# A change to a kernel

A Trainium2 kernel in raw Bass. Each change is traced through the code before it is run; then its result is given, and at the end why.

## The inputs

From the reference program:

~~~python
kernel_name = 'mk_xattn_seq_d2_seqx_r2_5af85a'
~~~

The reference program's inputs, by name, type and shape:

~~~text
x: float32 [16, 256, 512]
ctx_1024: float32 [16, 256, 512]
L0_xattn_ln1_g: float32 [512]
L0_xattn_ln1_b: float32 [512]
L0_xattn_ln2_g: float32 [512]
L0_xattn_ln2_b: float32 [512]
L0_xattn_ln3_g: float32 [512]
L0_xattn_ln3_b: float32 [512]
L0_xattn_a1_wq: float32 [512, 512]
L0_xattn_a1_wk: float32 [512, 512]
L0_xattn_a1_wv: float32 [512, 512]
L0_xattn_a1_wo: float32 [512, 512]
L0_xattn_a1_bo: float32 [512]
L0_xattn_a2_wq: float32 [512, 512]
L0_xattn_a2_wk: float32 [512, 512]
L0_xattn_a2_wv: float32 [512, 512]
L0_xattn_a2_wo: float32 [512, 512]
L0_xattn_a2_bo: float32 [512]
L0_xattn_ff_w1: float32 [512, 4096]
L0_xattn_ff_b1: float32 [4096]
L0_xattn_ff_w2: float32 [2048, 512]
L0_xattn_ff_b2: float32 [512]
L0_xattn_d_q1: float32 [1]
L0_xattn_d_k1: float32 [1]
L0_xattn_d_v1: float32 [1]
L0_xattn_d_w1: float32 [1]
L0_xattn_d_q2: float32 [1]
L0_xattn_d_k2: float32 [1]
L0_xattn_d_v2: float32 [1]
L0_xattn_d_w2: float32 [1]
L1_xattn_ln1_w: float32 [512]
L1_xattn_ln1_b: float32 [512]
L1_xattn_ln2_w: float32 [512]
L1_xattn_ln2_b: float32 [512]
L1_xattn_Wq: float32 [512, 512]
L1_xattn_bq: float32 [512]
L1_xattn_Wk: float32 [512, 512]
L1_xattn_bk: float32 [512]
L1_xattn_Wv: float32 [512, 512]
L1_xattn_bv: float32 [512]
~~~

## The kernel

This version passes the check below. Parts that the changes do not touch are left out, as marked.

~~~python
from contextlib import ExitStack
import concourse.bass as bass
from concourse import mybir
P = 128
ALU = mybir.AluOpType
ACT = mybir.ActivationFunctionType
F32 = mybir.dt.float32
BF16 = mybir.dt.bfloat16
F32R = mybir.dt.float32r
AX_X = mybir.AxisListType.X
B, TOK, D = 16, 256, 512
TT = TOK // P
KC = D // P
# ... lines 14 to 17 left out
GROUPS = H0 // 2
# ... lines 19 to 23 left out
NAMES = ["x", "ctx_1024"] + ["L0_xattn_" + n for n in (
    "ln1_g", "ln1_b", "ln2_g", "ln2_b", "ln3_g", "ln3_b", "a1_wq", "a1_wk", "a1_wv", "a1_wo", "a1_bo",
    "a2_wq", "a2_wk", "a2_wv", "a2_wo", "a2_bo", "ff_w1", "ff_b1", "ff_w2", "ff_b2",
    "d_q1", "d_k1", "d_v1", "d_w1", "d_q2", "d_k2", "d_v2", "d_w2")] + ["L1_xattn_" + n for n in (
    "ln1_w", "ln1_b", "ln2_w", "ln2_b", "Wq", "bq", "Wk", "bk", "Wv", "bv")]
def build(nc, t, out):
    ctx = ExitStack()
    def sb(stack, name, shape, dt=F32):
        return stack.enter_context(nc.sbuf_tensor(name, shape, dt))
    def ps(stack, name, shape, dt=F32):
        return stack.enter_context(nc.psum_tensor(name, shape, dt))
    def sem(name):
        return ctx.enter_context(nc.semaphore(name))
    with ctx:
# ... lines 38 to 51 left out
        cols = {n: sb(ctx, "c_" + n, [P, KC]) for n in
# ... lines 53 to 56 left out
        rows = {n: sb(ctx, "r_" + n, [P, D]) for n in ("ff_b2", "bv")}
        deltas = sb(ctx, "deltas", [P, 8])
        inv = sb(ctx, "inv", [P, 8])
        qk = sb(ctx, "qk", [P, 2])
# ... lines 61 to 68 stand in the diff
        consts_set = sem("consts_set")
        products_ready = sem("products_ready")
# ... lines 71 to 84 left out
        def w_view(w):
            return w.rearrange("(k p) n -> p k n", p=P)
# ... lines 87 to 101 left out
        def ln_xhat(dve, s, src, dst, n):
            dve.wait_ge(s["rstd_done"], n + 1)
            for j in range(TT):
                nc.vector.tensor_scalar(dst[:, j, :], src[:, j, :], mv[:, j, 0:1], rstd[:, j:j + 1],
                                        ALU.subtract, ALU.mult).then_inc(s["xhat_done"], 1)
# ... lines 107 to 113 left out
        def by_channel(bank, w, xT, j):
            for c in range(2):
                m = 2 * j + c
                for k in range(KC):
                    last = nc.tensor.matmul(bank[:, c * TOK:(c + 1) * TOK], w[:, k, m * P:(m + 1) * P], xT[:, k, :],
                                            start=(k == 0), stop=(k == KC - 1))
            return last
        def by_token(bank, w, xT, j):
# ... lines 122 to 127 stand in the diff
                k = 2 * j + c
                last = nc.scalar.activation(dst[:, k, :], bank[:, c * TOK:(c + 1) * TOK], ACT.Identity,
                                            bias=b[:, k:k + 1], scale=g[:, k:k + 1])
            last.then_inc(done, 1)
        def affine_dve(dst, bank, j, g, b, done):
            for c in range(2):
                k = 2 * j + c
                last = nc.vector.tensor_scalar(dst[:, k, :], bank[:, c * TOK:(c + 1) * TOK], g[:, k:k + 1],
                                               b[:, k:k + 1], ALU.mult, ALU.add)
            last.then_inc(done, 1)
# ... lines 138 to 148 left out
        ORDER = {
# ... lines 150 to 156 left out
        ROUNDS = B - 3
# ... lines 158 to 161 left out
        def before(stage, b, name, j):
            bank = bank_of(stage, name, j)
            n = fills_of(stage, bank).index((name, j))
            if stage != "first":
                n += len(fills_of("first", bank))
                n += len(fills_of("loop", bank)) * (b if stage == "loop" else ROUNDS)
            if stage == "last":
                n += len(fills_of("peeled", bank))
            return n
        QUANTISED = ("q1", "k1", "v1", "q2", "k2", "v2")
        def kind_of(name):
            return name.split("@")[0]
        def quantised_before(stage, b, name, j):
            def those(s):
                return [f for f in ORDER[s] if kind_of(f[0]) in QUANTISED]
# ... lines 177 to 192 left out
        def phase2(stage, b, n, fills, o_stage=None):
            if stage == "loop":
                base = 18 + 12 * b
            elif stage == "peeled":
                base = 18 + 12 * ROUNDS
            else:
                base = 18 + 12 * (ROUNDS + 1) + (6 if b == B - 1 else 0)
            return Phase(1, n, stage, b, fills, (base - 4, base - 2), base,
                         (stage, b, "o2" if isinstance(b, int) and b == B - 1 else "o1", 1))
# ... lines 202 to 207 stand in the diff
        P_Z = phase2("last", B - 1, 31, {})
        def round_phases(stage, b):
            two_ = phase2(stage, b, 2 * b + 2, PHASE2_FILLS)
            fills = PHASE1_FILLS if stage == "loop" else without(PHASE1_FILLS, "hT")
            one_ = phase1(stage, b, 2 * b + 3, fills)
            if stage == "loop":
                prev = Phase(0, 2 * b + 1, "loop", b - 1, PHASE1_FILLS, None, 18 + 12 * b - 6, one_.o_fill)
            else:
                prev = phase1("loop", b - 1, 2 * b + 1, PHASE1_FILLS)
# ... lines 217 to 223 stand in the diff
            x_bo = sb(one, "x_bo", [P, TT, D])
# ... lines 225 to 232 stand in the diff
            vQ = [sb(one, f"vQ{i}", [P, TT, D], BF16) for i in range(2)]
            shifted = sb(one, "shifted", [P, 2, D])
            e = sb(one, "e", [P, 2, 4, TOK])
            pq = sb(one, "pq", [P, 2, 4, TOK], BF16)
            pT = sb(one, "pT", [P, 2, 2, TT, TOK], BF16)
# ... lines 238 to 243 left out
            qk_scale4 = sb(one, "qk_scale4", [P, 2, 4])
            delta_w4 = sb(one, "delta_w4", [P, 2, 4])
            S = [ps(one, f"S{i}", [P, 2, 2, TOK]) for i in range(2)]
            T = ps(one, "T", [P, 2, TT, TOK], BF16)
# ... lines 248 to 253 stand in the diff
            x1_bo_done = sem("x1_bo_done")
            x2_stored = sem("x2_stored")
            pj_filled = [sem(f"pj_filled{i}") for i in range(2)]
            pj_emptied = [sem(f"pj_emptied{i}") for i in range(2)]
# ... lines 258 to 266 left out
            prob_quantised = sem("prob_quantised")
            prob_transposed = sem("prob_transposed")
# ... lines 269 to 274 stand in the diff
                eng.wait_ge(pj_emptied[bank_of(where[0], *where[2:])], before(*where) + 1)
            def ln_x1(b):
# ... lines 277 to 282 stand in the diff
                bank = bank_of(stage, name, j)
                n = before(*where)
                if not (isinstance(n, int) and n == 0):
                    pe.wait_ge(pj_emptied[bank], n)
                if kind == "hT" or kind == "h2T":
                    seq = {"hT@0": 0, "hT@1": 1, "hT": b + 3, "h2T": b + 1}[name]
                    m = 0 if name == "hT@0" else (1 if name == "hT@1" else (ln_x(seq) if kind == "hT" else ln_x1(seq)))
                    pe.wait_ge(ln["xhat_done"], TT * (m + 1))
                    ins = transpose_chunks(PJ[bank], xhat, j)
                elif kind == "ctxT":
                    seq = 0 if stage == "first" else b + 1
                    pe.wait_ge(ctx_loaded, 16 * (seq + 1))
                    ins = transpose_chunks(PJ[bank], ctx_in, j)
                elif kind in ("o1", "o2"):
# ... lines 297 to 300 left out
                    elif stage == "last":
                        done = 30 if kind == "o1" else 31
                    else:
# ... lines 304 to 329 stand in the diff
                if not (isinstance(ph.n, int) and ph.n == 0 and g < 2):
                    pe.wait_ge(exp_done, 4 * (ph.group(g) - 1))
                for i in range(2):
                    h = 2 * g + i
                    r = DH0 * (h % 4)
                    for qt in range(TT):
                        ins = nc.tensor.matmul(S[g % 2][:, i, qt, :],
                                               qT[ph.a][r:r + DH0, h // 4, qt * P:(qt + 1) * P],
                                               kT[ph.a][r:r + DH0, h // 4, :], start=True, stop=True)
                ins.then_inc(scores_done, 1)
            def pe_transpose_probs(pe, ph, g):
# ... lines 341 to 344 left out
                for i in range(2):
                    for qt in range(TT):
                        for kc in range(TT):
                            ins = nc.tensor.transpose(T[:, i, kc, qt * P:(qt + 1) * P],
                                                      pq[:, g % 2, 2 * i + qt, kc * P:(kc + 1) * P], ident16[:])
                ins.then_inc(prob_transposed, 1)
            def pe_pv(pe, ph, g):
# ... lines 352 to 354 left out
                if g % (GROUPS // 2) == 0 and not (isinstance(ph.n, int) and ph.n == 0 and g == 0):
                    pe.wait_ge(oT_done, 2 * ph.n + g // (GROUPS // 2))
                for i in range(2):
                    h = 2 * g + i
                    r = DH0 * (h % 4)
                    for kc in range(TT):
                        ins = nc.tensor.matmul(O[r:r + DH0, (h // 4) % 2, :],
                                               vQ[ph.a][:, kc, h * DH0:(h + 1) * DH0],
                                               pT[:, g % 2, i, kc, :], start=(kc == 0), stop=(kc == TT - 1))
                ins.then_inc(pv_done, 1)
            def pe_phase(pe, ph, prev, nxt):
                for g in range(GROUPS):
# ... lines 367 to 370 left out
                    fills = ph.steps(g)
# ... lines 372 to 390 left out
            def act_shift(act, where):
                stage, b, name, j = where
                bank = bank_of(stage, name, j)
                wait_filled(act, where)
                n = quantised_before(*where)
                if not (isinstance(n, int) and n < 2):
                    act.wait_ge(quantised, n - 1)
# ... lines 398 to 412 stand in the diff
                act.wait_ge(bias_done, n + 1)
                if not (isinstance(n, int) and n < 2):
                    act.wait_ge(prob_quantised, n - 1)
                for i in range(4):
                    nc.scalar.activation(e[:, s, i, :], S[s][:, i // 2, i % 2, :], ACT.Exp, bias=bias[:, s, i:i + 1],
                                         scale=qk_scale[:, ph.a:ph.a + 1],
                                         accum_out=sums[:, s, i:i + 1]).then_inc(exp_done, 1)
            def act_pT(act, ph, g):
                n = ph.group(g)
                act.wait_ge(prob_transposed, n + 1)
                if not (isinstance(n, int) and n < 2):
                    act.wait_ge(pv_done, n - 1)
                nc.scalar.copy(pT[:, g % 2], T[:]).then_inc(pT_done, 1)
            def act_oT(act, ph, half):
                act.wait_ge(pv_done, ph.group((half + 1) * GROUPS // 2))
                if half == 0 and ph.o_fill:
                    wait_filled(act, ph.o_fill)
                nc.scalar.activation(oT[:, 2 * half:2 * half + 2, :], O[:], ACT.Copy,
                                     scale=wv_scale[:, ph.a:ph.a + 1]).then_inc(oT_done, 1)
            def late(ph, prev, g):
                p, s = (ph, g - 1) if g else (prev, GROUPS - 1)
                if p is None:
                    return []
                return [at(p.stage, p.b, n, j) for n, j in p.steps(s) if kind_of(n) not in ("hT", "h2T", "ctxT")]
            def transposed(ph, g, j):
                return [at(ph.stage, ph.b, n, i) for n, i in ph.steps(g)
# ... lines 439 to 444 stand in the diff
                    if g == 7:
                        act_oT(act, ph, 0)
                    if g == 3 and prev:
                        act_oT(act, prev, 1)
# ... lines 449 to 461 left out
            def dve_quantise(dve, where):
                stage, b, name, j = where
                n = quantised_before(*where)
                bank = bank_of(stage, name, j)
# ... lines 466 to 468 left out
                dst = DEST[kind_of(name)]
                dst = dst[:, j, :] if name[0] == "v" else dst[:, 2 * j:2 * j + 2, :].rearrange("p c n -> p (c n)")
                dve.wait_ge(clipped, n + 1)
# ... lines 472 to 484 stand in the diff
                                        ALU.max, negate=True).then_inc(max_done, 1)
            def dve_probs(dve, ph, g):
# ... lines 487 to 497 left out
                nc.vector.tensor_scalar(pq[:, s], e[:, s], ROUND, ROUND, ALU.add,
                                        ALU.subtract).then_inc(prob_quantised, 1)
            def dve_residual(dve, where):
# ... lines 501 to 514 left out
                nc.vector.tensor_tensor(dst[:, j, :], PJ[j][:], src[:, j, :], ALU.add).then_inc(pj_emptied[j], 1)
            def dve_ln_x1(dve, stage, b, m):
                for j in range(TT):
                    wait_emptied(dve, (stage, b, "o1", j))
# ... lines 519 to 524 stand in the diff
                        dve_max(dve, nxt, 0)
                    for where in transposed(ph, g, 1):
# ... lines 527 to 533 left out
                    if ("o1", 1) in ph.steps(5):
# ... lines 535 to 538 left out
                    if ("hT", 1) in ph.steps(7):
# ... lines 540 to 542 left out
                        if g == 5:
                            ln_xhat(dve, ln, x_in, xhat, ln_x(ph.b + 3))
            def dve_drain(dve, ph):
                dve_probs(dve, ph, GROUPS - 1)
                for where in late(None, ph, 0):
                    dve_quantise(dve, where)
            def pool_bias(pool, ph, g):
                pool.wait_ge(max_done, ph.group(g) + 1)
                nc.gpsimd.tensor_tensor(bias[:, g % 2, :], negmax[:, g % 2, :], qk_scale4[:, ph.a, :],
                                        ALU.mult).then_inc(bias_done, 1)
            def pool_dsum(pool, ph, g):
                pool.wait_ge(exp_done, 4 * (ph.group(g) + 1))
                nc.gpsimd.tensor_tensor(dsum[:, g % 2, :], sums[:, g % 2, :], delta_w4[:, ph.a, :],
                                        ALU.mult).then_inc(dsum_done, 1)
            def pool_x_bo(pool, b):
                pool.wait_ge(x_loaded, 16 * (b + 1))
                for j in range(TT):
                    ins = nc.gpsimd.tensor_tensor(x_bo[:, j, :], x_in[:, j, :], rows["a1_bo"][:], ALU.add)
                ins.then_inc(x_bo_done, 1)
            def pool_x1_bo(pool, b):
                pool.wait_ge(x2_stored, 16 * b + 1)
# ... lines 564 to 575 stand in the diff
                    if g == 6 and ("o1", 1) in ph.steps(5):
                        ln_rstd(pool, ln, ln_x1(ph.b + 1))
                        if ph.stage != "last":
                            for j in range(TT):
                                wait_emptied(pool, (ph.stage, ph.b, "o1", j))
                            pool_x_bo(pool, ph.b + 2)
                    if g == 3 and ("hT", 1) in ph.steps(7):
# ... lines 583 to 587 left out
            TAIL = [("last", B - 2, n, j) for g in range(GROUPS)
                    for n, j in without(PHASE1_FILLS, "hT", "o2").get(g, [])]
            with nc.Block() as block:
                @block.sync
# ... lines 592 to 602 stand in the diff
                    wait_filled(sp, ("first", 0, "ctxT", 1))
                    sp.dma_start(ctx_in[:], ctx_v[1]).then_inc(ctx_loaded, 16)
                    sp.wait_ge(ln["xhat_done"], 2 * TT)
                    sp.wait_ge(x_bo_done, 2)
                    sp.dma_start(x_in[:], x_v[2]).then_inc(x_loaded, 16)
                    def store(stage, b, name="o2"):
                        for j in range(TT):
                            wait_emptied(sp, (stage, b, name, j))
                        sp.dma_start(mid[B - 1 if name == "o2@15" else b], x2[:]).then_inc(x2_stored, 16)
                    with sp.Fori(0, ROUNDS) as b:
                        sp.wait_ge(x_bo_done, b + 3)
                        sp.dma_start(x_in[:], x_v[b + 3]).then_inc(x_loaded, 16)
                        wait_filled(sp, ("loop", b, "ctxT", 1))
                        sp.dma_start(ctx_in[:], ctx_v[b + 2]).then_inc(ctx_loaded, 16)
                        store("loop", b)
                    wait_filled(sp, ("peeled", ROUNDS, "ctxT", 1))
# ... lines 619 to 624 left out
                def _(pool):
# ... lines 626 to 629 left out
                    nc.gpsimd.memset(neghalf[:], -0.5).then_inc(consts_set, 1)
                    nc.gpsimd.memset(credit[:], 0.0).then_inc(x2_stored, 1)
# ... lines 632 to 637 stand in the diff
                    pool_bias(pool, P_A, 0)
                    pool_phase(pool, P_A, None)
                    ln_rstd(pool, ln, 1)
# ... lines 641 to 646 stand in the diff
                    pool_phase(pool, P_B, two_)
                    with pool.Fori(0, ROUNDS) as b:
                        prev, two_, one_ = round_phases("loop", b)
                        pool_phase(pool, two_, one_)
                        pool_phase(pool, one_, phase2("loop", b + 1, 2 * b + 4, {}))
                    prev, two_, one_ = round_phases("peeled", ROUNDS)
# ... lines 653 to 658 stand in the diff
                @block.vector
                def _(dve):
# ... lines 661 to 668 left out
                    for a in range(2):
                        d = 4 * a
                        nc.vector.tensor_tensor(qk[:, a:a + 1], deltas[:, d:d + 1], deltas[:, d + 1:d + 2],
                                                ALU.mult).then_inc(products_ready, 1)
                        nc.vector.tensor_tensor(wv_scale[:, a:a + 1], deltas[:, d + 2:d + 3], deltas[:, d + 3:d + 4],
                                                ALU.mult).then_inc(scales_ready, 1)
# ... lines 675 to 677 left out
                    nc.vector.tensor_scalar(qk_scale[:], qk[:], SCALE0, None, ALU.mult).then_inc(scales_ready, 1)
                    nc.vector.tensor_scalar(bq_scaled[:], cols["bq"][:], SCALE1, None, ALU.mult).then_inc(
                        scales_ready, 1)
                    dve.wait_ge(scales_ready, 8)
                    for a in range(2):
# ... lines 683 to 688 stand in the diff
                    dve_phase(dve, P_A, None, None)
                    dve.wait_ge(x_loaded, 32)
                    ln_stats(dve, ln, x_in, 1)
                    dve_probs(dve, P_A, GROUPS - 1)
                    ln_xhat(dve, ln, x_in, xhat, 1)
                    for j in range(TT):
                        dve_residual(dve, ("first", 0, "o1", j))
                    dve_transposed(dve, ("first", 0, "hT@1", 1))
                    dve_ln_x1(dve, "first", 0, 2)
                    for where in HEAVY1:
                        dve_quantise(dve, where)
                    ln_xhat(dve, ln, x1, xhat, 2)
                    prev, two_, one_ = round_phases("loop", 0)
                    dve_max(dve, P_B, 0)
                    dve_phase(dve, P_B, None, two_)
                    with dve.Fori(0, ROUNDS) as b:
                        prev, two_, one_ = round_phases("loop", b)
                        dve_phase(dve, two_, prev, one_)
                        dve_phase(dve, one_, two_, phase2("loop", b + 1, 2 * b + 4, {}))
                    prev, two_, one_ = round_phases("peeled", ROUNDS)
# ... lines 709 to 724 left out
                @block.scalar
                def _(act):
# ... lines 727 to 732 stand in the diff
                    act_drain(act, P_A)
                    act_transposed(act, ("first", 0, "hT@1", 0))
# ... lines 735 to 737 left out
                    with act.Fori(0, ROUNDS) as b:
                        prev, two_, one_ = round_phases("loop", b)
                        act_phase(act, two_, prev)
                        act_phase(act, one_, two_)
                    prev, two_, one_ = round_phases("peeled", ROUNDS)
# ... lines 743 to 754 left out
                def _(pe):
# ... lines 756 to 763 left out
                    pe_drain(pe, P_A)
                    for name in ("o1", "hT@1"):
                        for j in range(2):
                            pe_fill(pe, ("first", 0, name, j))
                    for where in HEAVY1:
                        pe_fill(pe, where)
# ... lines 770 to 776 stand in the diff
                        pe_phase(pe, one_, two_, phase2("loop", b + 1, 2 * b + 4, {}))
                    prev, two_, one_ = round_phases("peeled", ROUNDS)
                    pe_phase(pe, two_, prev, one_)
# ... lines 780 to 787 left out
                    pe_phase(pe, P_Z, None, None)
                    pe_drain(pe, P_Z)
# ... lines 790 to 799 stand in the diff
            late_w_loaded = sem("late_w_loaded")
            for half in range(2):
              attends = half == 1
              tag = "AB"[half]
              with ExitStack() as two:
                up = sb(two, "up" + tag, [P, HC, 2, KC, 2, P], F32R)
                down = sb(two, "down" + tag, [P, HC, 2, D], F32R)
                stage = sb(two, "stage" + tag, [P, 3, 1024])
# ... lines 808 to 813 left out
                base = sb(two, "base" + tag, [P, TT, D])
# ... lines 815 to 833 left out
                AG = [ps(two, f"AG{i}{tag}", [P, 512]) for i in range(2)]
                Y = [ps(two, f"Y{i}{tag}", [P, 512]) for i in range(2)]
# ... lines 836 to 839 left out
                ln4 = ln_sems("ln" + tag)
                up_staged = [sem(f"up_staged{i}{tag}") for i in range(2)]
                down_staged = [sem(f"down_staged{i}{tag}") for i in range(2)]
                w_high_done = sem("w_high_done" + tag)
                w_low_done = sem("w_low_done" + tag)
# ... lines 845 to 885 left out
                def pe_project(pe, b, name, j, last=False):
# ... lines 887 to 889 left out
                    if name == "v":
                        ins = by_token(AG[j], w2["Wv"], cT, j)
                    else:
                        ins = by_channel(AG[j], w2["W" + name], h4T if name == "q" else cT, j)
                    ins.then_inc(ag_filled[j], 1)
                def pe_up(pe, b, f):
                    j = f % 2
                    pe.wait_ge(ag_emptied[j], fill2(b, f // 2))
                    if isinstance(b, int) and b == 0:
                        pe.wait_ge(w_low_done, 2 * (f + 1))
                    for g in range(2):
                        for k in range(KC):
                            ins = split_matmul(AG[j][:, g * TOK:(g + 1) * TOK], lambda l: up[:, f, l, k, g, :],
                                               lambda r: h3_parts[:, r, k, :], k == 0, k == KC - 1)
                    ins.then_inc(ag_filled[j], 1)
                def pe_down(pe, b, f):
# ... lines 906 to 908 left out
                    for tt in range(TT):
                        ins = split_matmul(Y[tt][:], lambda l: mid_parts[:, f % 2, l, tt * P:(tt + 1) * P],
                                           lambda r: down[:, f, r, :], f == 0, f == HC - 1)
                    ins.then_inc(down_done, 1)
                def pe_scores4(pe, b, h):
# ... lines 914 to 920 left out
                    for qt in range(TT):
                        ins = nc.tensor.matmul(S4[:, qt, :], q4T[r:r + DH1, h // 2, qt * P:(qt + 1) * P],
                                               k4T[r:r + DH1, h // 2, :], start=True, stop=True)
                    ins.then_inc(scores4_done, 1)
                def pe_transpose4(pe, b, h):
# ... lines 926 to 929 left out
                    for qt in range(TT):
                        for kc in range(TT):
                            ins = nc.tensor.transpose(T4[:, kc, qt * P:(qt + 1) * P],
                                                      e4[:, h % 2, qt, kc * P:(kc + 1) * P], ident[:])
                    ins.then_inc(probs4_transposed, 1)
                def pe_pv4(pe, b, h):
                    n = H1 * b + h
                    pe.wait_ge(p4T_done, n + 1)
                    for qt in range(TT):
                        for kc in range(TT):
                            ins = nc.tensor.matmul(O4[qt][:, h * DH1:(h + 1) * DH1],
# ... lines 941 to 943 left out
                    ins.then_inc(pv4_done, 1)
# ... lines 945 to 986 left out
                def act_weights_high(act, f):
                    act.wait_ge(up_staged[f % 2], 32 * (f // 2 + 1))
                    nc.scalar.copy(up[:, f, 0].rearrange("p k g n -> p g k n"), stage_up[:, f % 2]).then_inc(
                        w_high_done, 1)
                    act.wait_ge(down_staged[f % 2], 16 * (f // 2 + 1))
                    nc.scalar.copy(down[:, f, 0, :], stage_down[:, f % 2, :]).then_inc(w_high_done, 1)
                def act_post(act, b, name, last=False):
# ... lines 994 to 1001 left out
                    if name == "v":
                        nc.scalar.copy(v4[:, 0, :], AG[0][:]).then_inc(ag_emptied[0], 1)
                    else:
                        for c in range(2):
                            if name == "q":
                                ins = nc.scalar.activation(q4T[:, c, :], AG[0][:, c * TOK:(c + 1) * TOK],
# ... lines 1008 to 1011 left out
                        ins.then_inc(ag_emptied[0], 1)
                def act_h3_high(act, b):
# ... lines 1014 to 1018 left out
                    nc.scalar.copy(h3_parts[:, 0, 0:2, :], h3T[:, 0:2, :]).then_inc(h3_high_done, 1)
# ... lines 1020 to 1032 left out
                def act_p4T(act, b, h):
# ... lines 1034 to 1036 left out
                    nc.scalar.copy(p4T[:, h % 2], T4).then_inc(p4T_done, 1)
# ... lines 1038 to 1060 left out
                def dve_weights_low(dve, f):
                    dve.wait_ge(w_high_done, 2 * (f + 1))
                    nc.vector.tensor_tensor(up[:, f, 1].rearrange("p k g n -> p g k n"), stage_up[:, f % 2],
                                            up[:, f, 0].rearrange("p k g n -> p g k n"), ALU.subtract).then_inc(
                        w_low_done, 1)
                    nc.vector.tensor_tensor(down[:, f, 1, :], stage_down[:, f % 2, :], down[:, f, 0, :],
                                            ALU.subtract).then_inc(w_low_done, 1)
                def dve_post(dve, b, name, last=False):
# ... lines 1069 to 1078 left out
                    else:
# ... lines 1080 to 1086 left out
                        ins.then_inc(ag_emptied[1], 1)
                def dve_h3_parts(dve, b):
# ... lines 1089 to 1095 left out
                    nc.vector.tensor_tensor(h3_parts[:, 1, 2:4, :], h3T[:, 2:4, :], h3_parts[:, 0, 2:4, :],
                                            ALU.subtract).then_inc(h3_low_done, 1)
                def dve_gated(dve, b, f):
# ... lines 1099 to 1103 left out
                    nc.vector.scalar_tensor_tensor(out=mid_act[:, f % 2, :], in0=AG[f % 2][:, 0:TOK],
                                                   scalar=ff_b1[:, c:c + 1], in1=gate[:, f % 2, :], op0=ALU.add,
                                                   op1=ALU.mult).then_inc(mid_done, 1)
# ... lines 1107 to 1115 left out
                def dve_result(dve, b):
# ... lines 1117 to 1122 left out
                    for qt in range(TT):
                        nc.vector.tensor_tensor(res[:, qt, :].rearrange("p (h d) -> p h d", h=H1),
                                                O4[qt][:].rearrange("p (h d) -> p h d", h=H1),
                                                rsum4[:, qt, :].unsqueeze(2).to_broadcast([P, H1, DH1]),
                                                ALU.mult).then_inc(normed, 1)
# ... lines 1128 to 1363 left out
~~~

## The check

Each version is built for the chip and then run in the instruction-level simulator with its race detector on. The run must end, and the outputs must be finite and agree with the reference within bounds. A version can fail by a data race, a semaphore race, a deadlock, NaN or inf, wrong values, a read of memory that it has not written, or a refusal by the build. The simulator fills memory that was never written with NaN and refuses most reads of bytes that still belong to an earlier tile.

## Change 1, to the kernel above

~~~diff
--- before.py
+++ after.py
@@ -29,7 +29,10 @@
 def build(nc, t, out):
     ctx = ExitStack()
     def sb(stack, name, shape, dt=F32):
-        return stack.enter_context(nc.sbuf_tensor(name, shape, dt))
+        h = nc.sbuf_tensor(name, shape, dt)
+        r_ = stack.enter_context(h)
+        print("ALLOC", name, shape, [getattr(r_, q, None) for q in ("base","addr","offset","address","base_addr")])
+        return r_
     def ps(stack, name, shape, dt=F32):
         return stack.enter_context(nc.psum_tensor(name, shape, dt))
     def sem(name):
@@ -61,8 +64,6 @@
         qk_scale = sb(ctx, "qk_scale", [P, 2])
         wv_scale = sb(ctx, "wv_scale", [P, 2])
         consts_loaded = sem("consts_loaded")
-        attn_w_loaded = {n: sem(f"loaded_{n}") for n in
-                         ("a1_wq", "a1_wk", "a1_wv", "a1_wo", "a2_wq", "a2_wk", "a2_wv", "a2_wo")}
         ident_zeroed = sem("ident_zeroed")
         ident_ready = sem("ident_ready")
         ident16_ready = sem("ident16_ready")
@@ -122,6 +123,22 @@
             for k in range(KC):
                 last = nc.tensor.matmul(bank[:], xT[:, k, j * P:(j + 1) * P], w[:, k, :],
                                         start=(k == 0), stop=(k == KC - 1))
+            return last
+        def split_matmul(acc, lhs, rhs, start, stop):
+            for i, (l, r) in enumerate(((0, 0), (0, 1), (1, 0))):
+                last = nc.tensor.matmul(acc, lhs(l), rhs(r), start=(start and i == 0), stop=(stop and i == 2))
+            return last
+        def by_channel_split(bank, w, xT, j):
+            for c in range(2):
+                m = 2 * j + c
+                for k in range(KC):
+                    last = split_matmul(bank[:, c * TOK:(c + 1) * TOK], lambda l: w[:, l, k, m * P:(m + 1) * P],
+                                        lambda r: xT[:, r, k, :], k == 0, k == KC - 1)
+            return last
+        def by_token_split(bank, w, xT, j):
+            for k in range(KC):
+                last = split_matmul(bank[:], lambda l: xT[:, l, k, j * P:(j + 1) * P], lambda r: w[:, r, k, :],
+                                    k == 0, k == KC - 1)
             return last
         def affine_act(dst, bank, j, g, b, done):
             for c in range(2):
@@ -202,6 +219,24 @@
         def phase1(stage, b, n, fills):
             base = 18 + 12 * (b if stage == "loop" else ROUNDS)
             return Phase(0, n, stage, b, fills, (base + 3, base + 4), base + 6, (stage, b, "o2", 1))
+        TURNED = ("hT", "h2T", "ctxT")
+        def turned_before(stage, b, name, j, kinds=TURNED):
+            def those(s, fills=None):
+                return [f[0] for f in (ORDER[s] if fills is None else fills)
+                        if f[1] == 0 and kind_of(f[0]) in TURNED]
+            n = 0
+            if stage != "first":
+                n += len(those("first")) + len(those("loop")) * (b if stage == "loop" else ROUNDS)
+            if stage == "last":
+                n += len(those("peeled"))
+            here = those(stage, ORDER[stage][:ORDER[stage].index((name, j))])
+            while here and kind_of(here[-1]) not in kinds:
+                here.pop()
+            return n + len(here)
+        WEIGHTS = ("a1_wq", "a1_wk", "a1_wv", "a1_wo", "a2_wk", "a2_wq", "a2_wv", "a2_wo")
+        W_CHUNKS = len(WEIGHTS) * KC
+        STAGES = 2 * TT
+        FIRST_CHUNKS = 3 * KC
         P_A = Phase(0, 0, "first", 0, {7: both("ctxT")}, (3, 4), 6)
         P_B = Phase(0, 1, "first", -1, FIRST_FILLS, (9, 10), 12, ("first", 0, "o1", 1))
         P_Y = phase2("last", B - 2, 30, {4: [("o1", 0)], 5: [("o1", 1)], 7: both("ctxT")})
@@ -217,7 +252,7 @@
             return prev, two_, one_
         with ExitStack() as one:
             rows.update({n: sb(one, "r_" + n, [P, D]) for n in ("a1_bo", "a2_bo")})
-            w1 = {n: sb(one, "w_" + n, [P, KC, D]) for n in
+            w1 = {n: sb(one, "w_" + n, [P, 2, KC, D], F32R) for n in
                   ("a1_wq", "a1_wk", "a1_wv", "a1_wo", "a2_wq", "a2_wk", "a2_wv", "a2_wo")}
             x_in = sb(one, "x_in", [P, TT, D])
             ctx_in = sb(one, "ctx_in", [P, TT, D])
@@ -225,9 +260,10 @@
             x1 = sb(one, "x1", [P, TT, D])
             x2 = sb(one, "x2", [P, TT, D])
             xhat = sb(one, "xhat", [P, TT, D])
-            hT = sb(one, "hT", [P, KC, TOK])
-            ctxT = sb(one, "ctxT", [P, KC, TOK])
-            oT = sb(one, "oT", [P, KC, TOK])
+            turned = sb(one, "turned", [P, KC, TOK])
+            hT = sb(one, "hT", [P, 2, KC, TOK], F32R)
+            ctxT = sb(one, "ctxT", [P, 2, KC, TOK], F32R)
+            oT = sb(one, "oT", [P, 2, KC, TOK], F32R)
             qT = [sb(one, f"qT{i}", [P, KC, TOK], BF16) for i in range(2)]
             kT = [sb(one, f"kT{i}", [P, KC, TOK], BF16) for i in range(2)]
             vQ = [sb(one, f"vQ{i}", [P, TT, D], BF16) for i in range(2)]
@@ -248,6 +284,12 @@
             O = ps(one, "O", [P, 2, TOK])
             PJ = [ps(one, f"PJ{i}", [P, 512]) for i in range(2)]
             ln = ln_sems("ln")
+            w_staged = [sem(f"w_staged{i}") for i in range(STAGES)]
+            w_high_done = sem("w_high_done")
+            w_low_done = sem("w_low_done")
+            turned_high_done = sem("turned_high_done")
+            turned_low_done = sem("turned_low_done")
+            oT_high_done = sem("oT_high_done")
             x_loaded = sem("x_loaded")
             ctx_loaded = sem("ctx_loaded")
             x_bo_done = sem("x_bo_done")
@@ -269,6 +311,20 @@
             pT_done = sem("pT_done")
             pv_done = sem("pv_done")
             oT_done = sem("oT_done")
+            def stage_of(c):
+                i = c % STAGES
+                return (x1 if i < TT else x2)[:, i % TT, :]
+            def act_weight_high(act, c):
+                act.wait_ge(w_staged[c % STAGES], 16 * (c // STAGES + 1))
+                nc.scalar.copy(w1[WEIGHTS[c // KC]][:, 0, c % KC, :], stage_of(c)).then_inc(w_high_done, 1)
+            def dve_weight_low(dve, c):
+                dve.wait_ge(w_high_done, c + 1)
+                w = w1[WEIGHTS[c // KC]]
+                nc.vector.tensor_tensor(w[:, 1, c % KC, :], stage_of(c), w[:, 0, c % KC, :],
+                                        ALU.subtract).then_inc(w_low_done, 1)
+            def chunks_beside(g):
+                n = -(-(W_CHUNKS - FIRST_CHUNKS) // GROUPS)
+                return range(FIRST_CHUNKS + n * g, min(FIRST_CHUNKS + n * (g + 1), W_CHUNKS))
             def wait_filled(eng, where):
                 eng.wait_ge(pj_filled[bank_of(where[0], *where[2:])], before(*where) + 1)
             def wait_emptied(eng, where):
@@ -277,6 +333,8 @@
                 return 2 * b + 2 if not (isinstance(b, int) and b == B - 1) else 2 * b + 1
             def ln_x(b):
                 return 2 * b - 1
+            def wait_weight(pe, name):
+                pe.wait_ge(w_low_done, KC * (WEIGHTS.index(name) + 1))
             def pe_fill(pe, where):
                 stage, b, name, j = where
                 kind = kind_of(name)
@@ -304,26 +362,16 @@
                         done = 2 * b + (2 if kind == "o1" else 3)
                     pe.wait_ge(oT_done, 2 * done)
                     if stage == "first":
-                        pe.wait_ge(attn_w_loaded["a1_wo"], 16)
-                    ins = by_token(PJ[bank], w1["a1_wo" if kind == "o1" else "a2_wo"], oT, j)
+                        wait_weight(pe, "a1_wo")
+                    ins = by_token_split(PJ[bank], w1["a1_wo" if kind == "o1" else "a2_wo"], oT, j)
                 else:
-                    if kind in ("q1", "k1", "v1"):
-                        for i in range(2):
-                            if stage == "first":
-                                wait_emptied(pe, (stage, b, "hT" + name[2:], i))
-                            else:
-                                pe.wait_ge(pj_emptied[i], before(stage, b, "q1", i) - i)
-                    else:
-                        for i in range(2):
-                            wait_emptied(pe, (stage, b, "h2T", i))
-                            if kind != "q2":
-                                wait_emptied(pe, (stage, b, "ctxT", i))
+                    from_ctx = kind in ("k2", "v2")
+                    pe.wait_ge(turned_low_done, 2 * turned_before(*where, ("ctxT",) if from_ctx else ("hT", "h2T")))
                     w = "a" + kind[1] + "_w" + kind[0]
                     if stage == "first":
-                        pe.wait_ge(attn_w_loaded[w], 16)
-                    w = w1[w]
-                    xT = ctxT if kind in ("k2", "v2") else hT
-                    ins = (by_token if kind[0] == "v" else by_channel)(PJ[bank], w, xT, j)
+                        wait_weight(pe, w)
+                    ins = (by_token_split if kind[0] == "v" else by_channel_split)(
+                        PJ[bank], w1[w], ctxT if from_ctx else hT, j)
                 ins.then_inc(pj_filled[bank], 1)
             def pe_scores(pe, ph, g):
                 pe.wait_ge(quantised, ph.q_at[g // (GROUPS // 2)])
@@ -398,15 +446,22 @@
                 d = DELTA[kind_of(name)]
                 nc.scalar.activation(shifted[:, bank, :], PJ[bank][:], ACT.Identity, bias=round_col[:, 0:1],
                                      scale=inv[:, d:d + 1]).then_inc(pj_emptied[bank], 1)
+            def parts_of(where):
+                return ctxT if kind_of(where[2]) == "ctxT" else hT
             def act_transposed(act, where):
                 stage, b, name, j = where
+                n = turned_before(*where)
                 wait_filled(act, where)
+                if not (isinstance(n, int) and n == 0):
+                    act.wait_ge(turned_low_done, 2 * n)
                 if kind_of(name) == "ctxT":
-                    nc.scalar.copy(ctxT[:, 0:2, :], PJ[0][:].rearrange("p (c n) -> p c n", c=2)).then_inc(
+                    nc.scalar.copy(turned[:, 0:2, :], PJ[0][:].rearrange("p (c n) -> p c n", c=2)).then_inc(
                         pj_emptied[0], 1)
                 else:
                     i = "2" if kind_of(name) == "h2T" else "1"
-                    affine_act(hT, PJ[0], 0, cols[f"ln{i}_g"], cols[f"ln{i}_b"], pj_emptied[0])
+                    affine_act(turned, PJ[0], 0, cols[f"ln{i}_g"], cols[f"ln{i}_b"], pj_emptied[0])
+                wait_emptied(act, where)
+                nc.scalar.copy(parts_of(where)[:, 0, 0:2, :], turned[:, 0:2, :]).then_inc(turned_high_done, 1)
             def act_exp(act, ph, g):
                 n = ph.group(g)
                 s = g % 2
@@ -427,8 +482,8 @@
                 act.wait_ge(pv_done, ph.group((half + 1) * GROUPS // 2))
                 if half == 0 and ph.o_fill:
                     wait_filled(act, ph.o_fill)
-                nc.scalar.activation(oT[:, 2 * half:2 * half + 2, :], O[:], ACT.Copy,
-                                     scale=wv_scale[:, ph.a:ph.a + 1]).then_inc(oT_done, 1)
+                nc.scalar.activation(oT[:, 0, 2 * half:2 * half + 2, :], O[:], ACT.Copy,
+                                     scale=wv_scale[:, ph.a:ph.a + 1]).then_inc(oT_high_done, 1)
             def late(ph, prev, g):
                 p, s = (ph, g - 1) if g else (prev, GROUPS - 1)
                 if p is None:
@@ -439,6 +494,9 @@
                         if kind_of(n) in ("hT", "h2T", "ctxT") and i == j]
             def act_phase(act, ph, prev):
                 for g in range(GROUPS):
+                    if ph is P_A:
+                        for c in chunks_beside(g):
+                            act_weight_high(act, c)
                     for where in late(ph, prev, g):
                         if kind_of(where[2]) in QUANTISED:
                             act_shift(act, where)
@@ -472,13 +530,26 @@
                 nc.vector.tensor_scalar(dst, shifted[:, bank, :], ROUND, None, ALU.subtract).then_inc(quantised, 1)
             def dve_transposed(dve, where):
                 stage, b, name, j = where
+                n = turned_before(stage, b, name, 0)
                 wait_filled(dve, where)
                 if kind_of(name) == "ctxT":
-                    nc.vector.tensor_copy(ctxT[:, 2:4, :], PJ[1][:].rearrange("p (c n) -> p c n", c=2)).then_inc(
+                    nc.vector.tensor_copy(turned[:, 2:4, :], PJ[1][:].rearrange("p (c n) -> p c n", c=2)).then_inc(
                         pj_emptied[1], 1)
                 else:
                     i = "2" if kind_of(name) == "h2T" else "1"
-                    affine_dve(hT, PJ[1], 1, cols[f"ln{i}_g"], cols[f"ln{i}_b"], pj_emptied[1])
+                    affine_dve(turned, PJ[1], 1, cols[f"ln{i}_g"], cols[f"ln{i}_b"], pj_emptied[1])
+                wait_emptied(dve, where)
+                parts = parts_of(where)
+                nc.vector.tensor_copy(parts[:, 0, 2:4, :], turned[:, 2:4, :]).then_inc(turned_high_done, 1)
+                dve.wait_ge(turned_high_done, 2 * (n + 1))
+                nc.vector.tensor_tensor(parts[:, 1, 2:4, :], turned[:, 2:4, :], parts[:, 0, 2:4, :],
+                                        ALU.subtract).then_inc(turned_low_done, 1)
+            def dve_oT_low(dve, ph, half):
+                dve.wait_ge(oT_high_done, 2 * ph.n + half + 1)
+                cut = slice(2 * half, 2 * half + 2)
+                nc.vector.scalar_tensor_tensor(out=oT[:, 1, cut, :], in0=O[:], scalar=wv_scale[:, ph.a:ph.a + 1],
+                                               in1=oT[:, 0, cut, :], op0=ALU.mult,
+                                               op1=ALU.subtract).then_inc(oT_done, 1)
             def dve_max(dve, ph, g):
                 dve.wait_ge(scores_done, ph.group(g) + 1)
                 nc.vector.tensor_reduce(negmax[:, g % 2, :], S[g % 2][:].rearrange("p i q n -> p (i q) n"), AX_X,
@@ -519,6 +590,13 @@
                 ln_stats(dve, ln, x1, m)
             def dve_phase(dve, ph, prev, nxt):
                 for g in range(GROUPS):
+                    if ph is P_A:
+                        for c in chunks_beside(g):
+                            dve_weight_low(dve, c)
+                    if g == 7:
+                        dve_oT_low(dve, ph, 0)
+                    if g == 3 and prev:
+                        dve_oT_low(dve, prev, 1)
                     if g + 1 < GROUPS:
                         dve_max(dve, ph, g + 1)
                     elif nxt:
@@ -546,6 +624,7 @@
                 dve_probs(dve, ph, GROUPS - 1)
                 for where in late(None, ph, 0):
                     dve_quantise(dve, where)
+                dve_oT_low(dve, ph, 1)
             def pool_bias(pool, ph, g):
                 pool.wait_ge(max_done, ph.group(g) + 1)
                 nc.gpsimd.tensor_tensor(bias[:, g % 2, :], negmax[:, g % 2, :], qk_scale4[:, ph.a, :],
@@ -564,12 +643,20 @@
                 for j in range(TT):
                     ins = nc.gpsimd.tensor_tensor(x2[:, j, :], x1[:, j, :], rows["a2_bo"][:], ALU.add)
                 ins.then_inc(x1_bo_done, 1)
+            def pool_turned_low(pool, where):
+                n = turned_before(*where)
+                pool.wait_ge(turned_high_done, 2 * (n + 1))
+                parts = parts_of(where)
+                nc.gpsimd.tensor_tensor(parts[:, 1, 0:2, :], turned[:, 0:2, :], parts[:, 0, 0:2, :],
+                                        ALU.subtract).then_inc(turned_low_done, 1)
             def pool_phase(pool, ph, nxt):
                 for g in range(GROUPS):
                     if g + 1 < GROUPS:
                         pool_bias(pool, ph, g + 1)
                     elif nxt:
                         pool_bias(pool, nxt, 0)
+                    for where in transposed(ph, g, 0):
+                        pool_turned_low(pool, where)
                     if ph.a == 1 and g == 2 and ("o1", 1) in ph.steps(5):
                         pool_x1_bo(pool, ph.b)
                     pool_dsum(pool, ph, g)
@@ -592,11 +679,13 @@
                 def _(sp):
                     sp.dma_start(x_in[:], x_v[0]).then_inc(x_loaded, 16)
                     load_consts(sp)
-                    for n in ("a1_wq", "a1_wk", "a1_wv"):
-                        sp.dma_start(w1[n][:], w_view(t[n])).then_inc(attn_w_loaded[n], 16)
                     sp.dma_start(ctx_in[:], ctx_v[0]).then_inc(ctx_loaded, 16)
-                    for n in ("a1_wo", "a2_wk", "a2_wq", "a2_wv", "a2_wo"):
-                        sp.dma_start(w1[n][:], w_view(t[n])).then_inc(attn_w_loaded[n], 16)
+                    for c in range(W_CHUNKS):
+                        if c >= STAGES:
+                            sp.wait_ge(w_low_done, c - STAGES + 1)
+                        k = c % KC
+                        sp.dma_start(stage_of(c), t[WEIGHTS[c // KC]][k * P:(k + 1) * P, :]).then_inc(
+                            w_staged[c % STAGES], 16)
                     sp.wait_ge(ln["xhat_done"], TT)
                     sp.wait_ge(x_bo_done, 1)
                     sp.dma_start(x_in[:], x_v[1]).then_inc(x_loaded, 16)
@@ -632,6 +721,7 @@
                     nc.gpsimd.memset(eps[:], EPS).then_inc(consts_set, 1)
                     pool.wait_ge(consts_set, 2)
                     ln_rstd(pool, ln, 0)
+                    pool_turned_low(pool, ("first", 0, "hT@0", 0))
                     pool.wait_ge(consts_loaded, N_CONSTS)
                     pool_x_bo(pool, 0)
                     pool.wait_ge(scales_ready, 10)
@@ -641,6 +731,7 @@
                     for j in range(TT):
                         wait_emptied(pool, ("first", 0, "o1", j))
                     pool_x_bo(pool, 1)
+                    pool_turned_low(pool, ("first", 0, "hT@1", 0))
                     ln_rstd(pool, ln, 2)
                     prev, two_, one_ = round_phases("loop", 0)
                     pool_bias(pool, P_B, 0)
@@ -653,6 +744,7 @@
                     pool_phase(pool, two_, one_)
                     pool_phase(pool, one_, P_Y)
                     pool_phase(pool, P_Y, None)
+                    pool_turned_low(pool, ("last", B - 2, "h2T", 0))
                     pool_x1_bo(pool, B - 1)
                     pool_bias(pool, P_Z, 0)
                     pool_phase(pool, P_Z, None)
@@ -683,6 +775,8 @@
                         nc.vector.tensor_copy(qk_scale4[:, a, :], qk_scale[:, a:a + 1].to_broadcast([P, 4]))\
                             .then_inc(scales_ready, 1)
                     dve_transposed(dve, ("first", 0, "hT@0", 1))
+                    for c in range(FIRST_CHUNKS):
+                        dve_weight_low(dve, c)
                     for where in HEAVY0:
                         dve_quantise(dve, where)
                     dve_max(dve, P_A, 0)
@@ -691,6 +785,7 @@
                     ln_stats(dve, ln, x_in, 1)
                     dve_probs(dve, P_A, GROUPS - 1)
                     ln_xhat(dve, ln, x_in, xhat, 1)
+                    dve_oT_low(dve, P_A, 1)
                     for j in range(TT):
                         dve_residual(dve, ("first", 0, "o1", j))
                     dve_transposed(dve, ("first", 0, "hT@1", 1))
@@ -727,6 +822,8 @@
                     act.wait_ge(consts_loaded, N_CONSTS)
                     act.wait_ge(scales_ready, 10)
                     act_transposed(act, ("first", 0, "hT@0", 0))
+                    for c in range(FIRST_CHUNKS):
+                        act_weight_high(act, c)
                     for where in HEAVY0:
                         act_shift(act, where)
                     act_phase(act, P_A, None)
@@ -770,7 +867,7 @@
                     prev, two_, one_ = round_phases("loop", 0)
                     pe_scores(pe, P_B, 0)
                     pe_phase(pe, P_B, None, two_)
-                    pe.wait_ge(attn_w_loaded["a2_wo"], 16)
+                    wait_weight(pe, "a2_wo")
                     with pe.Fori(0, ROUNDS) as b:
                         prev, two_, one_ = round_phases("loop", b)
                         pe_phase(pe, two_, prev, one_)
@@ -790,10 +887,6 @@
                     for j in range(2):
                         pe_fill(pe, ("last", B - 2, "o2@15", j))
         HC = FC // 2
-        def split_matmul(acc, lhs, rhs, start, stop):
-            for i, (l, r) in enumerate(((0, 0), (0, 1), (1, 0))):
-                last = nc.tensor.matmul(acc, lhs(l), rhs(r), start=(start and i == 0), stop=(stop and i == 2))
-            return last
         with ExitStack() as both_halves:
             w2 = {n: sb(both_halves, "w_" + n, [P, KC, D]) for n in ("Wq", "Wk", "Wv")}
             part = nc.dram_tensor("part_dram", (B, P, TT, D), F32).ap()
~~~

### Trace

1. The hunks in order.
   - `sb` enters the same `nc.sbuf_tensor` handle and prints a line.
   - The `attn_w_loaded` dictionary of semaphores goes.
   - `split_matmul` moves up, and `by_channel_split` and `by_token_split` are new.
   - `turned_before`, `WEIGHTS`, `W_CHUNKS`, `STAGES` and `FIRST_CHUNKS` are new.
   - `w1` becomes `[P, 2, KC, D]` F32R for eight names.
   - `turned` is added, and `hT`, `ctxT` and `oT` become `[P, 2, KC, TOK]` F32R.
   - Semaphores `w_staged` (4), `w_high_done`, `w_low_done`, `turned_high_done`, `turned_low_done` and `oT_high_done` are new.
   - `stage_of`, `act_weight_high`, `dve_weight_low` and `chunks_beside` stage weights through `x1` and `x2`.
   - `pe_fill` waits on `w_low_done` and `turned_low_done`.
   - `act_transposed`, `dve_transposed` and `pool_turned_low` split transposed data into high and low parts.
   - `act_oT` and `dve_oT_low` split `oT`.
   - SP loads weights in 32 chunks, and the phase functions and engine prologues call the new helpers.

2. The `sb` hunk. Does the edited helper change what is allocated? `r_ = stack.enter_context(h)` returns the same object as before, and the `getattr` calls have the default `None`. The printing has no effect on the kernel.

3. Space, `w1`. The constants are `P = 128`, `KC = D // P = 4`, `D = 512`, `TOK = 256`, `TT = 2`. One weight takes 2 x 4 x 512 x 4 = 16384 bytes per partition. Eight names are in the comprehension, so 131072 bytes, where the earlier shape took 65536. The growth is large, so the total is formed.

4. Space, float tiles of `[P, TT, D]`. Each takes 2 x 512 x 4 = 4096 bytes. `x_in`, `ctx_in`, `x_bo`, `x1`, `x2` and `xhat` all remain alive in the stack `one`. `x_in`, `ctx_in`, `x_bo`, `x1` and `x2` appear in the diff or the listing, and `xhat = sb(one, "xhat", [P, TT, D])` is a context line. Six give 24576 bytes. Running total 155648.

5. Space, transposed tiles. `turned` is 4 x 256 x 4 = 4096. `hT`, `ctxT` and `oT` are 2 x 4 x 256 x 4 = 8192 each, 24576 together. Running total 155648 + 4096 + 24576 = 184320.

6. Space, bf16 operands. `qT` is two tiles of 4 x 256 x 2 = 2048, giving 4096. `kT` is the same, 4096. `vQ` is two tiles of 2 x 512 x 2 = 2048, giving 4096. Running total 196608.

7. Space, working tiles. `shifted` is 2 x 512 x 4 = 4096. `e` is 2 x 4 x 256 x 4 = 8192. `pq` is 2 x 4 x 256 x 2 = 4096. `pT` is 2 x 2 x 2 x 256 x 2 = 4096. These add 20480. Running total 217088.

8. Space, rows. `rows` for `ff_b2` and `bv` come from `ctx`, 2 x 2048 = 4096. The `a1_bo` and `a2_bo` rows in `one` add 4096. Total of printed tensors: 225280 bytes, which is 220 KiB. The small ones (`cols`, `deltas`, the identities, statistics) come on top and can only raise it.

9. What is the limit? The Trainium skill's page "SBUF — State Buffer" gives 224 KiB active per partition and about 208 KiB after the 16 KiB descriptor scratch, 212992 bytes. The sum exceeds this by 12288 bytes before any small tensor. The gap is over 5 KiB, so rounding does not decide it. Can any of these overlap? All are entered into `ctx` or `one`, and `one` is not closed until the first part has been emitted. Nothing printed frees a tile between them. Did the earlier version fit? Subtracting 65536 for `w1`, 4096 for `turned` and 12288 for the three doubled tiles gives 143360 bytes, which fits and agrees with the passing state.

10. Weight staging. Do the chunks cover all 32? `FIRST_CHUNKS` = 12. In `chunks_beside`, n = ceil(20/8) = 3: g=0 takes 12..14, g=3 takes 21..23, g=6 takes 30 and 31, g=7 is `range(33, 32)` and empty. SP at c=4 waits `w_low_done` >= 1, so slot 0 is free after chunk 0's subtract; at c=31 it waits >= 28, which frees the slot of chunk 27. Each slot has its own semaphore with 16 per load, and chunk 31 waits slot 3 for 16 x 8 = 128. No wait here is short, and no two loads in flight share a semaphore.

11. Is staging through `x1` disturbed by the first residual? `dve_residual(dve, ("first", 0, "o1", j))` stands after `dve_phase(dve, P_A, None, None)`, in which the last `dve_weight_low` waited for the scalar copy of chunk 31. The residual's wait for `pj_filled` covers the reads of the slots, since the PE fills `o1` only after `oT_done` >= 2, which the second `dve_oT_low` raises behind them. The PE also reaches `o1` only after `wait_weight(pe, "a1_wo")`.

12. `turned`. Can the scalar engine overwrite `turned[:, 0:2]` while Pool reads it? `act.wait_ge(turned_low_done, 2 * n)` needs both low increments of every earlier fill. A later DVE increment cannot stand in for a missing Pool one, since DVE first waits `turned_high_done` >= 2(n+1), which includes the scalar copy behind that same wait. The order of fills in `ORDER` is left out, so the exact n is not confirmed.

13. `oT`. `act_oT` waits `pv_done` and, at half 0, the last reader's fill. `dve_oT_low` waits `oT_high_done` >= 2n + half + 1, reads `O` after the scalar read has completed, and only then raises `oT_done`, for which `pe_pv` waits before refilling `O`. The two engines therefore do not meet in that PSUM bank. The operation has one PSUM tensor input, which is legal. `pool_turned_low` names only SBUF operands, legal for GpSimd.

14. Weighing. The synchronisation traced above holds as far as the printed lines show. The space total does not: 220 KiB of simultaneously live tensors against about 208 KiB usable. Allocation happens during the build, before any instruction is simulated, and does not depend on a schedule. The remaining doubt is whether the scratch region is really withheld, since 220 KiB plus small tensors would be near 224 KiB. The added allocation print suits a version in which space is in question, yet the engine code is complete and not a stub. The forecast is a build refusal for lack of SBUF space while the tensors of `one` are being entered.

Verdict before the run: the build refuses it (chance of passing: 6 in 100).

### Result

The version was refused by the build.

~~~text
AssertionError: ran out of SBUF while allocating tensor e (dt.float32[128, 2, 4, 256]); need 8192B, have 2176B (base=227168, top=229344)
  line 1454, in kernel: build(nc, t, out)
  line 271, in build: e = sb(one, "e", [P, 2, 4, TOK])
  line 33, in sb: r_ = stack.enter_context(h)
~~~

## Trying a fix

Steps 8 and 9 found it: "ran out of SBUF". The message adds that `e` needs 8192 bytes with 2176 left, and step 7's `pq` and `pT` need 8192 more. A repair must free over 14208; unsplitting the two output projections, the only readers of `oT`, frees 20480.

~~~diff
--- before.py
+++ after.py
@@ -234,5 +234,5 @@
                 here.pop()
             return n + len(here)
-        WEIGHTS = ("a1_wq", "a1_wk", "a1_wv", "a1_wo", "a2_wk", "a2_wq", "a2_wv", "a2_wo")
+        WEIGHTS = ("a1_wq", "a1_wk", "a1_wv", "a2_wk", "a2_wq", "a2_wv")
         W_CHUNKS = len(WEIGHTS) * KC
         STAGES = 2 * TT
@@ -253,6 +253,6 @@
         with ExitStack() as one:
             rows.update({n: sb(one, "r_" + n, [P, D]) for n in ("a1_bo", "a2_bo")})
-            w1 = {n: sb(one, "w_" + n, [P, 2, KC, D], F32R) for n in
-                  ("a1_wq", "a1_wk", "a1_wv", "a1_wo", "a2_wq", "a2_wk", "a2_wv", "a2_wo")}
+            w1 = {n: sb(one, "w_" + n, [P, 2, KC, D], F32R) for n in WEIGHTS}
+            w1.update({n: sb(one, "w_" + n, [P, KC, D]) for n in ("a1_wo", "a2_wo")})
             x_in = sb(one, "x_in", [P, TT, D])
             ctx_in = sb(one, "ctx_in", [P, TT, D])
@@ -264,5 +264,5 @@
             hT = sb(one, "hT", [P, 2, KC, TOK], F32R)
             ctxT = sb(one, "ctxT", [P, 2, KC, TOK], F32R)
-            oT = sb(one, "oT", [P, 2, KC, TOK], F32R)
+            oT = sb(one, "oT", [P, KC, TOK])
             qT = [sb(one, f"qT{i}", [P, KC, TOK], BF16) for i in range(2)]
             kT = [sb(one, f"kT{i}", [P, KC, TOK], BF16) for i in range(2)]
@@ -290,5 +290,5 @@
             turned_high_done = sem("turned_high_done")
             turned_low_done = sem("turned_low_done")
-            oT_high_done = sem("oT_high_done")
+            wo_loaded = sem("wo_loaded")
             x_loaded = sem("x_loaded")
             ctx_loaded = sem("ctx_loaded")
@@ -363,6 +363,6 @@
                     pe.wait_ge(oT_done, 2 * done)
                     if stage == "first":
-                        wait_weight(pe, "a1_wo")
-                    ins = by_token_split(PJ[bank], w1["a1_wo" if kind == "o1" else "a2_wo"], oT, j)
+                        pe.wait_ge(wo_loaded, 32)
+                    ins = by_token(PJ[bank], w1["a1_wo" if kind == "o1" else "a2_wo"], oT, j)
                 else:
                     from_ctx = kind in ("k2", "v2")
@@ -483,6 +483,6 @@
                 if half == 0 and ph.o_fill:
                     wait_filled(act, ph.o_fill)
-                nc.scalar.activation(oT[:, 0, 2 * half:2 * half + 2, :], O[:], ACT.Copy,
-                                     scale=wv_scale[:, ph.a:ph.a + 1]).then_inc(oT_high_done, 1)
+                nc.scalar.activation(oT[:, 2 * half:2 * half + 2, :], O[:], ACT.Copy,
+                                     scale=wv_scale[:, ph.a:ph.a + 1]).then_inc(oT_done, 1)
             def late(ph, prev, g):
                 p, s = (ph, g - 1) if g else (prev, GROUPS - 1)
@@ -545,10 +545,4 @@
                 nc.vector.tensor_tensor(parts[:, 1, 2:4, :], turned[:, 2:4, :], parts[:, 0, 2:4, :],
                                         ALU.subtract).then_inc(turned_low_done, 1)
-            def dve_oT_low(dve, ph, half):
-                dve.wait_ge(oT_high_done, 2 * ph.n + half + 1)
-                cut = slice(2 * half, 2 * half + 2)
-                nc.vector.scalar_tensor_tensor(out=oT[:, 1, cut, :], in0=O[:], scalar=wv_scale[:, ph.a:ph.a + 1],
-                                               in1=oT[:, 0, cut, :], op0=ALU.mult,
-                                               op1=ALU.subtract).then_inc(oT_done, 1)
             def dve_max(dve, ph, g):
                 dve.wait_ge(scores_done, ph.group(g) + 1)
@@ -594,8 +588,4 @@
                         for c in chunks_beside(g):
                             dve_weight_low(dve, c)
-                    if g == 7:
-                        dve_oT_low(dve, ph, 0)
-                    if g == 3 and prev:
-                        dve_oT_low(dve, prev, 1)
                     if g + 1 < GROUPS:
                         dve_max(dve, ph, g + 1)
@@ -625,5 +615,4 @@
                 for where in late(None, ph, 0):
                     dve_quantise(dve, where)
-                dve_oT_low(dve, ph, 1)
             def pool_bias(pool, ph, g):
                 pool.wait_ge(max_done, ph.group(g) + 1)
@@ -687,4 +676,6 @@
                         sp.dma_start(stage_of(c), t[WEIGHTS[c // KC]][k * P:(k + 1) * P, :]).then_inc(
                             w_staged[c % STAGES], 16)
+                    for n in ("a1_wo", "a2_wo"):
+                        sp.dma_start(w1[n][:], w_view(t[n])).then_inc(wo_loaded, 16)
                     sp.wait_ge(ln["xhat_done"], TT)
                     sp.wait_ge(x_bo_done, 1)
@@ -786,5 +777,4 @@
                     dve_probs(dve, P_A, GROUPS - 1)
                     ln_xhat(dve, ln, x_in, xhat, 1)
-                    dve_oT_low(dve, P_A, 1)
                     for j in range(TT):
                         dve_residual(dve, ("first", 0, "o1", j))
@@ -868,5 +858,4 @@
                     pe_scores(pe, P_B, 0)
                     pe_phase(pe, P_B, None, two_)
-                    wait_weight(pe, "a2_wo")
                     with pe.Fori(0, ROUNDS) as b:
                         prev, two_, one_ = round_phases("loop", b)
~~~

The base before `e` falls from 227168 to 206688; `e`, `pq` and `pT` reach 223072, leaving 6272 bytes below 229344 for the small tiles. Six weights make 24 chunks, all staged by g=5, and `wo_loaded` reaches 32 only after both loads. The main risk is a hidden fault: `dve_transposed` now waits for the scalar engine, whose step order is partly left out, so a deadlock is possible. A pass is moderately likely. Chance of passing: 66 in 100.

The patched version passed the check.

The passing check confirms that the smaller tiles fit and that the feared deadlock, a guess at left-out step order, did not show; the patched version was not run on a chip. The shortage is cured for the check. Given up is the split of both output projections, with `dve_oT_low`. "the only readers of `oT`" is false: `dve_oT_low` also read it, `in1=oT[:, 0, cut, :]`.

## Why change 1 failed

The rule comes from the message: each tensor that `nc.sbuf_tensor` allocates must fit between the allocator's base and its top, beside everything still held by an open stack. Before the change one fp32 copy of each weight and of `hT`, `ctxT` and `oT` left room for all of `one`. The high and low copies, with `turned`, added 81920 bytes per partition.

On a chip. The build refuses this version, so no program exists and nothing reaches a chip.

The trace in hindsight. The forecast was right. Steps 3 to 9 decided it, and their totals recount correctly, as does the 143360 of the earlier shape.

The message prints a base and a top of 229344, which are addresses and not the room for tensors, so it does not contradict the about 208 KiB that step 9 took from the skill page. The printed tensors up to `vQ` and `shifted`, with the four rows, sum to 208896, so the base stood 18272 bytes above them. That fits a 16384 scratch placed below plus 1888, mostly small tensors, though no printed line shows it. Step 14's doubt is settled for the outcome: the build ran out. Step 12 rested on the left-out `ORDER`; the patched version keeps the `turned` handshake and passed.

To carry over. When a change adds or enlarges resident tensors, as a split into high and low parts does, multiply each new shape out in bytes per partition and add up every tensor that any open stack holds at the same time, including those allocated after the enlarged ones.
